# A change to a kernel

A Trainium2 kernel in raw Bass. Each change is traced through the code before it is run; then its result is given, and at the end why.

## The inputs

From the reference program:

~~~python
kernel_name = 'mk_decoder_preln_d2_seqx_r4_e1f229'
~~~

The reference program's inputs, by name, type and shape:

~~~text
x: float32 [8, 512, 256]
ctx_1024: float32 [8, 64, 256]
mask_Bx1xSxS2_bk1: bool [8, 1, 512, 64]
L0_attn_w_q: float32 [256, 1024]
L0_attn_w_k: float32 [256, 1024]
L0_attn_w_v: float32 [256, 1024]
L0_attn_w_proj: float32 [1024, 256]
L0_attn_b_proj: float32 [256]
L0_attn_ln_gamma: float32 [256]
L0_attn_ln_beta: float32 [256]
L0_xattn_Wq: float32 [256, 256]
L0_xattn_bq: float32 [256]
L0_xattn_Wk: float32 [256, 256]
L0_xattn_bk: float32 [256]
L0_xattn_Wv: float32 [256, 256]
L0_xattn_bv: float32 [256]
L0_ffn_W1: float32 [8, 1024, 256]
L0_ffn_b1: float32 [8, 1024]
L0_ffn_W2: float32 [8, 256, 1024]
L0_ffn_b2: float32 [8, 256]
L1_attn_gate_norm_w: float32 [256]
L1_attn_gate_in_norm_w: float32 [256]
L1_attn_gate_w: float32 [8, 256]
L1_attn_gp_norm_w: float32 [8, 256]
L1_attn_gp_w: float32 [8, 1024, 256]
L1_attn_dp_norm_w: float32 [8, 512]
L1_attn_dp_w: float32 [8, 256, 512]
L1_xattn_Wq: float32 [256, 256]
L1_xattn_bq: float32 [256]
L1_xattn_Wk: float32 [256, 256]
L1_xattn_bk: float32 [256]
L1_xattn_Wv: float32 [256, 256]
L1_xattn_bv: float32 [256]
L1_xattn_Wo: float32 [256, 256]
L1_xattn_bo: float32 [256]
L1_ffn_w1: float32 [1024, 256]
L1_ffn_b1: float32 [1024]
L1_ffn_w2: float32 [256, 1024]
L1_ffn_b2: float32 [256]
~~~

## The kernel

This version passes the check below. Parts that the changes do not touch are left out, as marked.

~~~python
from contextlib import ExitStack
import numpy as np
import concourse.bass as bass
from concourse import mybir
F32 = mybir.dt.float32
F16 = mybir.dt.float16
BF16 = mybir.dt.bfloat16
I32 = mybir.dt.int32
U32 = mybir.dt.uint32
U8 = mybir.dt.uint8
ALU = mybir.AluOpType
ACT = mybir.ActivationFunctionType
AX = mybir.AxisListType
RMAX = bass.bass_isa.ReduceOp.max
RADD = bass.bass_isa.ReduceOp.add
N_LAYERS = 6
P = 128
B, S, D = 8, 512, 256
TT = S // P
NT = B * TT
DC = D // P
SK = 64
# ... lines 23 to 27 left out
        self.X = self.sb("X", [P, NT + TT, D], F32)
        self.ident = self.sb("ident", [P, P], F32)
        self.ident16 = self.sb("ident16", [P, P], BF16)
        self.ones_row = self.sb("ones_row", [1, P], F32)
        self.ps = ctx.enter_context(nc.psum_tensor("ps", [P, 8, 512], F32))
# ... lines 33 to 38 left out
class LayerNorm:
# ... lines 40 to 44 left out
        self.half = core.sb(f"{tag}_half", [P, TT], F32, ctx)
        self.rstd = core.sb(f"{tag}_rstd", [P, TT], F32, ctx)
        self.tmp = core.sb(f"{tag}_tmp", [P, TT], F32, ctx)
    def statistics(self, dve, rows):
        nc = self.core.nc
        for t in range(TT):
            nc.vector.bn_stats(self.stats[:, t, :], rows(t))
        dve.drain()
        for t in range(TT):
            nc.vector.bn_aggr(self.mean_var[:, t, :], self.stats[:, t, :])
        dve.drain()
    def inverse_root(self, dve):
        nc = self.core.nc
        nc.vector.tensor_scalar(self.var[:], self.mean_var[:, :, 1], self.eps, None, ALU.add)
        dve.drain()
        rsqrt(nc, dve, self.rstd[:], self.var[:], self.half[:], self.tmp[:])
    def normalise(self, nc, t, out, row):
        return nc.vector.tensor_scalar(out, row, self.mean_var[:, t, 0:1], self.rstd[:, t:t + 1],
                                       ALU.subtract, ALU.mult)
# ... lines 64 to 76 left out
def load_block(core, x):
    nc = core.nc
    with ExitStack() as ctx:
        loaded = core.sem("stream_loaded")
        blank = core.sem("constants_blank")
        made = core.sem("constants_made")
        with nc.Block() as block:
# ... lines 84 to 96 left out
            def _(pool):
                nc.gpsimd.memset(core.ident[:], 0.0).then_inc(blank, 1)
                pool.wait_ge(blank, 1)
                nc.gpsimd.affine_select(out=core.ident[:], in_=core.ident[:], compare_op=ALU.not_equal, fill=1.0,
                                        base=0, pattern=[[-1, P]], channel_multiplier=1).then_inc(made, 1)
# ... lines 102 to 112 left out
def self_attention(core, w_q, w_k, w_v, w_proj, b_proj, gamma, beta):
    nc, X, ps, ident = core.nc, core.X, core.ps, core.ident
    H, HD = 16, 64
    HH = H * HD
    HC = HH // P
    KT = TT
    ROWS_UP, PROD_DOWN = 2.0 ** 8, 2.0 ** -16
    TOP_DOWN = 2.0 ** -15
    PROBS_UP = 8 * float(np.log(2.0))
    with ExitStack() as ctx:
# ... lines 123 to 126 left out
        wp = sb("wp", [P, HC, D])
        bias, gam, bet = (sb(n, [P, D]) for n in ("bias", "gam", "bet"))
        peak, peak_all = sb("peak", [P, 3]), sb("peak_all", [P, 3])
        power, up, down = sb("power", [P, 3], I32), sb("up", [P, 3], I32), sb("down", [P, 3], I32)
        s_scale, probs_up = sb("s_scale", [P, 1]), sb("probs_up", [P, 1])
        ln = LayerNorm(core, ctx, "a_ln", 1e-5)
        ln_y = LayerNorm(core, ctx, "a_lny", 1e-6)
# ... lines 134 to 136 left out
        qT, kT = sb("qT", [P, 2, HC, S], F16), sb("kT", [P, 2, HC, S], F16)
        v_hi = sb("v_hi", [P, KT, H, HD + 1], F16)
        v_lo = sb("v_lo", [P, KT, H, HD], F16)
        probs = sb("probs", [P, 2, KT, S])
        p_hi, p_lo = sb("p_hi", [P, 2, KT, S], F16), sb("p_lo", [P, 2, KT, S], F16)
        top = sb("top", [P, 3, TT])
        ident_down = sb("ident_down", [P, P])
        neg_up = sb("neg_up", [P, P], F16)
        diag = sb("diag", [P, 3, TT, P], F16)
        inv = sb("inv", [P, TT])
        o = sb("o", [P, TT, HH])
        oT = sb("oT", [P, 2, HC, P])
        w_in = [probs[:, 0].rearrange("p k q -> p (k q)"), probs[:, 1].rearrange("p k q -> p (k q)"),
                o[:, 0:2, :].rearrange("p t n -> p (t n)")]
        loaded = lasting("loaded")
        peaked, peaks_all, w_split = sem("peaked"), sem("peaks_all"), sem("w_split")
        xn_rows, xn_kept = sem("xn_rows"), sem("xn_kept")
        turned, xnT_hi, xnT_made = sem("turned"), sem("xnT_hi"), sem("xnT_made")
        proj_full, proj_hi, proj_made = sem("proj_full"), sem("proj_hi"), sem("proj_made")
        y_based = sem("y_based")
        max_full, max_taken, max_ready = sem("max_full"), sem("max_taken"), sem("max_ready")
        diag_ready = sem("diag_ready")
        st_full, st_taken, probs_ready, p_made = sem("st_full"), sem("st_taken"), sem("probs_ready"), sem("p_made")
        av_full, av_taken = sem("av_full"), sem("av_taken")
        oT_full, oT_full_dve, oT_act, oT_dve = sem("oT_full"), sem("oT_full_dve"), sem("oT_act"), sem("oT_dve")
        out_full, out_taken = sem("out_full"), sem("out_taken")
        z_ready = sem("z_ready")
        MAX0, ST0, AV, MISC = 0, 2, 6, 7
        GROUPS = 2 * HC + 2 * TT
        PARTS = ((0, 0), (0, 1), (1, 0))
        TURN_AT = (9, 11)
        with nc.Block() as block:
            @block.sync
            def _(sp):
                for dst, src in zip(w_in, (w_q, w_k, w_v)):
                    sp.dma_start(dst.rearrange("p (c n) -> p c n", n=HH), src.rearrange("(c p) n -> p c n", p=P)).then_inc(loaded, 16)
                sp.dma_start(wp[:], w_proj.rearrange("(c p) n -> p c n", p=P)).then_inc(loaded, 16)
# ... lines 174 to 200 stand in the diff
                                place = dict(start=(n == c == 0), stop=(n == len(PARTS) - 1 and c == DC - 1))
                                if g < 2 * HC:
                                    w = (wq, wk)[g % 2]
                                    last = nc.tensor.matmul(slot, w[:, i, c, (g // 2) * P:(g // 2 + 1) * P], xnT[:, j, c, :], **place)
                                else:
                                    t, half = divmod(g - 2 * HC, 2)
# ... lines 207 to 254 stand in the diff
                        pe.wait_ge(diag_ready, 1)
                        pe.sem_inc(diag_ready, -1)
                        key_scores(h, 0)
                        if h + 2 < H:
                            row_scores(h + 2, 1)
# ... lines 260 to 315 stand in the diff
                        slot = ps[:, ST0 + g % 4, :]
                        if g < 2 * HC:
                            dst = (qT, kT)[g % 2][:, 0, g // 2, :]
                        else:
                            t, half = divmod(g - 2 * HC, 2)
# ... lines 321 to 326 stand in the diff
                            act.sem_inc(st_full, -1)
                            scores = ps[:, ST0 + 2 * half:ST0 + 2 * half + 2, :]
                            part = slice(2 * half, 2 * half + 2)
                            nc.scalar.activation(p_hi[:, h % 2, part, :], scores, ACT.Exp, bias=probs_up[:], scale=s_scale[:])
# ... lines 331 to 343 stand in the diff
                    for t in tiles:
                        ln.normalise(nc, t, xn[:, t, :], X[:, b * TT + t, :])
                def rows_made():
                    dve.drain().then_inc(xn_rows, 1)
                    dve.drain().then_inc(xn_kept, 1)
                def turn_rest(c):
                    dve.wait_ge(xnT_hi, 1)
# ... lines 351 to 356 stand in the diff
                nc.vector.tensor_scalar(ident_down[:], ident[:], TOP_DOWN, None, ALU.mult)
                ln.statistics(dve, lambda t: X[:, t, :])
                ln.inverse_root(dve)
                normalise(0, range(TT))
                rows_made()
                dve.wait_ge(loaded, 16 * 7)
                for i in range(3):
                    nc.vector.tensor_reduce(peak[:, i:i + 1], w_in[i], AX.X, ALU.max, apply_absolute_value=True)
                dve.drain().then_inc(peaked, 1)
                for c in range(DC):
                    turn_rest(c)
                dve.wait_ge(peaks_all, 1)
                dve.sem_inc(peaks_all, -1)
                nc.vector.tensor_scalar(peak_all[:], peak_all[:], 2.0 ** -100, None, ALU.max)
                dve.drain()
                nc.vector.tensor_scalar(power[:], peak_all[:].bitcast(I32), 23, None, ALU.arith_shift_right)
                dve.drain()
                nc.vector.tensor_scalar(up[:], power[:], -1.0, 2.0 * 127 + 11, ALU.mult, ALU.add)
                nc.vector.tensor_scalar(down[:], power[:], -3.0, None, ALU.add)
                dve.drain()
                nc.vector.tensor_scalar(up[:], up[:], 23, None, ALU.logical_shift_left)
                nc.vector.tensor_scalar(down[:], down[:], 23, None, ALU.logical_shift_left)
                dve.drain()
                w_up, w_down = up[:].bitcast(F32), down[:].bitcast(F32)
                nc.vector.scalar_tensor_tensor(out=s_scale[:], in0=w_down[:, 0:1], scalar=HD ** -0.5, in1=w_down[:, 1:2],
                                               op0=ALU.mult, op1=ALU.mult)
                nc.vector.tensor_scalar(wp[:], wp[:], w_down[:, 2:3], None, ALU.mult)
                flat = lambda w, i: w[:, i].rearrange("p c n -> p (c n)")
                for i, w in enumerate((wq, wk, wv)):
                    nc.vector.tensor_scalar(flat(w, 0), w_in[i], w_up[:, i:i + 1], None, ALU.mult)
                dve.drain()
                for i, w in enumerate((wq, wk, wv)):
# ... lines 389 to 497 stand in the diff
                    seq = X[:, bass.ds(b * TT, TT), :]
                    nc.gpsimd.tensor_tensor(seq, seq, each(bet), ALU.add)
# ... lines 500 to 507 stand in the diff
        self.ln = LayerNorm(core, ctx, f"{tag}_ln", 1e-5)
        self.xn = core.sb(f"{tag}_xn", [P, TT, D], F32, ctx)
        self.xnT = core.sb(f"{tag}_xnT", [P, DC, S], F32, ctx)
        self.rows_made = core.sem(f"{tag}_rows_made", ctx)
        self.turned = core.sem(f"{tag}_turned", ctx)
        self.turned_out = core.sem(f"{tag}_turned_out", ctx)
    def rows(self, dve, b):
        ln, X = self.ln, self.core.X
        ln.statistics(dve, lambda t: X[:, b * TT + t, :])
        ln.inverse_root(dve)
        for t in range(TT):
            ln.normalise(self.core.nc, t, self.xn[:, t, :], X[:, b * TT + t, :])
        dve.drain().then_inc(self.rows_made, 1)
    def turn(self, pe):
        nc, ps = self.core.nc, self.core.ps
        pe.wait_ge(self.rows_made, 1)
        pe.sem_inc(self.rows_made, -1)
        for c in range(DC):
# ... lines 526 to 528 left out
            for t in range(TT):
                last = nc.tensor.transpose(ps[:, self.bank, t * P:(t + 1) * P],
                                           self.xn[:, t, c * P:(c + 1) * P], self.core.ident[:])
# ... lines 532 to 534 left out
    def turn_out(self, act):
        for c in range(DC):
            act.wait_ge(self.turned, 1)
            act.sem_inc(self.turned, -1)
            self.core.nc.scalar.activation(self.xnT[:, c, :], self.core.ps[:, self.bank, :],
                                           ACT.Copy).then_inc(self.turned_out, 1)
def cross_attention(core, context, w_q, b_q, w_k, b_k, w_v, b_v):
    nc, X, ps, ident = core.nc, core.X, core.ps, core.ident
    KEYS = B * SK
    CT = KEYS // P
    with ExitStack() as ctx:
# ... lines 546 to 550 left out
        peak, peak_all, step, per_step = (sb(n, [P, 3]) for n in ("peak", "peak_all", "step", "per_step"))
# ... lines 552 to 555 left out
        kT, wk_all = sb("kT", [P, DC, KEYS]), sb("wk_all", [P, DC, KEYS])
        bk_row = sb("bk_row", [1, KEYS])
        v = sb("v", [SK, B, D])
        top, sums, inv = (sb(n, [P, TT]) for n in ("top", "sums", "inv"))
        probs = sb("probs", [P, TT, SK])
        probsT = sb("probsT", [SK, S])
        loaded = lasting("loaded")
        peak_ready, peaks_all = sem("peak_ready"), sem("peaks_all")
        w_round, pre_full, pre_out, v_full, v_out = (sem(n) for n in ("w_round", "pre_full", "pre_out", "v_full", "v_out"))
        sc_full, less_top, exp_done, exp_pe = (sem(n) for n in ("sc_full", "less_top", "exp_done", "exp_pe"))
        pT_full, pT_out, out_full, out_done = (sem(n) for n in ("pT_full", "pT_out", "out_full", "out_done"))
        with nc.Block() as block:
            @block.sync
            def _(sp):
# ... lines 570 to 572 left out
                for dst, src in ((bq_col, b_q), (bk_col, b_k)):
                    for c in range(DC):
                        sp.dma_start(dst[:, c:c + 1], src[c * P:(c + 1) * P].unsqueeze(1)).then_inc(loaded, 16)
# ... lines 576 to 578 left out
            def _(pool):
                pool.wait_ge(peak_ready, 1)
                pool.sem_inc(peak_ready, -1)
                nc.gpsimd.partition_all_reduce(peak_all[:], peak[:], P, RMAX).then_inc(peaks_all, 1)
            @block.vector
            def _(dve):
# ... lines 585 to 589 left out
                dve.wait_ge(peaks_all, 1)
                dve.sem_inc(peaks_all, -1)
# ... lines 592 to 605 left out
                with dve.Fori(0, B) as b:
# ... lines 607 to 611 left out
                    nc.vector.tensor_tensor(probs[:], scores, top[:].unsqueeze(2).broadcast_to([P, TT, SK]),
                                            ALU.subtract).then_inc(less_top, 1)
# ... lines 614 to 620 left out
                    for t in range(TT):
                        dve.wait_ge(out_full, 1)
                        dve.sem_inc(out_full, -1)
# ... lines 624 to 628 left out
            def _(pe):
# ... lines 630 to 672 left out
                with pe.Fori(0, B) as b:
# ... lines 674 to 689 left out
                    for t in range(TT):
                        nc.tensor.matmul(ps[:, 2 + t, 0:D], probsT[:, t * P:(t + 1) * P], v[:, b, :],
                                         start=True, stop=True).then_inc(out_full, 1)
# ... lines 693 to 695 left out
            def _(act):
                act.wait_ge(loaded, 16 * 9)
                for c in range(DC):
                    act.wait_ge(pre_full, 1)
                    act.sem_inc(pre_full, -1)
                    nc.scalar.activation(cT[:, c, :], ps[:, c, :], ACT.Copy).then_inc(pre_out, 1)
# ... lines 702 to 704 left out
                nc.scalar.activation(wqT[:].rearrange("p c n -> p (c n)"), ps[:, 2, :], ACT.Copy).then_inc(pre_out, 1)
                for m in range(DC):
                    act.wait_ge(pre_full, 1)
                    act.sem_inc(pre_full, -1)
                    nc.scalar.activation(kT[:, m, :], ps[:, 3 + m, :], ACT.Identity, bias=bk_col[:, m:m + 1]).then_inc(pre_out, 1)
                for m in range(DC):
                    act.wait_ge(pre_full, 1)
                    act.sem_inc(pre_full, -1)
                    nc.scalar.activation(wk_all[:, m, :], ps[:, m, :], ACT.Copy).then_inc(pre_out, 1)
                act.wait_ge(pre_full, 1)
                act.sem_inc(pre_full, -1)
                nc.scalar.activation(bk_row[:], ps[0:1, 2, :], ACT.Copy).then_inc(pre_out, 1)
                with act.Fori(0, B) as b:
                    act.wait_ge(less_top, 1)
                    act.sem_inc(less_top, -1)
                    nc.scalar.activation(probs[:], probs[:], ACT.Exp, scale=D ** -0.5).then_inc(exp_done, 1)
# ... lines 721 to 724 left out
                    nc.scalar.activation(probsT[:], ps[0:SK, 1, :], ACT.Copy).then_inc(pT_out, 1)
def linear_pair(core, w_1, b_1, w_2, b_2):
    nc, X, ps, ident = core.nc, core.X, core.ps, core.ident
    F = 1024
    FC = F // P
    with ExitStack() as ctx:
# ... lines 731 to 745 left out
        out_full, out_done = sem("out_full"), sem("out_done")
        with nc.Block() as block:
            @block.sync
            def _(sp):
                sp.dma_start(b1_rows[:], b_1.rearrange("g (c p) -> (g c) p", p=P)).then_inc(b_loaded, 16)
                sp.dma_start(b2_row[:], b_2.unsqueeze(0)).then_inc(b_loaded, 16)
# ... lines 752 to 763 left out
            def _(pe):
                pe.wait_ge(b_loaded, 32)
                nc.tensor.transpose(ps[:, 0, 0:B * FC], b1_rows[:], ident[0:B * FC, 0:B * FC]).then_inc(b1_full, 1)
# ... lines 767 to 769 left out
                with pe.Fori(0, B // 2) as pair:
                    for j in range(2):
# ... lines 772 to 798 left out
                        for t in range(TT):
# ... lines 800 to 802 left out
                            nc.tensor.matmul(ps[:, t, 0:D], core.ones_row[:], bias[:], start=False,
                                             stop=True).then_inc(out_full, 1)
# ... lines 805 to 809 left out
            def _(act):
                ahead.turn_out(act)
                with act.Fori(0, B // 2) as pair:
                    for j in range(2):
                        for i in range(2):
                            act.wait_ge(w2T_full, 1)
                            act.sem_inc(w2T_full, -1)
                            nc.scalar.activation(w2T[:, 2 * i:2 * i + 2, :].rearrange("p c h -> p (c h)"), ps[:, i, :],
                                                 ACT.Copy).then_inc(w2T_act, 1)
                        for m in range(DC):
                            act.wait_ge(wT_full, 1)
                            act.sem_inc(wT_full, -1)
                            nc.scalar.activation(wT[:, m, :], ps[:, 4 + m, 0:D], ACT.Copy).then_inc(wT_out, 1)
# ... lines 823 to 849 left out
def quantise_rows(nc, dve, rows, peak, step, per_step, out, scale_tile):
    nc.vector.tensor_reduce(peak, rows, AX.X, ALU.max, apply_absolute_value=True)
# ... lines 852 to 859 left out
    for t in range(TT):
        part, factor = scale_tile(t)
# ... lines 862 to 864 left out
def experts(core, gate_norm, gate_in_norm, gate_w, up_norm, up_w, down_norm, down_w):
    nc, X, ps, ident, ident16 = core.nc, core.X, core.ps, core.ident, core.ident16
    E, I, K = 8, 512, 2
# ... lines 868 to 872 left out
    OC, IC = O // P, I // P
# ... lines 874 to 876 left out
    with ExitStack() as outer:
        slot = core.sb("m_slot", [P, K, NT], U32, outer)
        share = core.sb("m_share", [P, K, NT], F32, outer)
        with ExitStack() as ctx:
# ... lines 881 to 888 left out
            value, half, tmp, rstd = (sb(n, [P, NT]) for n in ("value", "half", "tmp", "rstd"))
# ... lines 890 to 901 left out
            top, sums, ones_col = sb("top", [P, NT]), sb("sums", [P, NT]), sb("ones_col", [P, NT])
            before = sb("before", [P, NT, E])
# ... lines 904 to 1364 left out
def masked_attention(core, context, mask, w_q, b_q, w_k, b_k, w_v, b_v, w_o, b_o):
    nc, X, ps, ident = core.nc, core.X, core.ps, core.ident
    H = 16
    HD = D // H
    HPC = P // HD
    KEYS = B * SK
    CT = KEYS // P
    PC = H * SK // P
    with ExitStack() as ctx:
# ... lines 1374 to 1384 left out
        kT = sb("kT", [P, DC, KEYS])
        k_blocks = sb("k_blocks", [P, DC, HPC, KEYS])
        v_blocks = sb("v_blocks", [P, B, D])
        qT = sb("qT", [P, DC, S])
        s = sb("s", [P, 2, H, SK])
        top, sums, inv = sb("top", [P, 2, H]), sb("sums", [P, H]), sb("inv", [P, H])
        pT = sb("pT", [P, PC, P])
        o, oT = sb("o", [P, D]), sb("oT", [P, DC, P])
        loaded, made = lasting("loaded"), sem("made")
# ... lines 1394 to 1397 left out
        pT_full, pT_out, av_full, o_made = (sem(n) for n in ("pT_full", "pT_out", "av_full", "o_made"))
        oT_full, oT_out, out_full, out_done = (sem(n) for n in ("oT_full", "oT_out", "out_full", "out_done"))
        SC, PT, AV, OT, OUT = 0, 2, 4, 5, 6
# ... lines 1401 to 1598 left out
    nc, X, ps, ident, ident16 = core.nc, core.X, core.ps, core.ident, core.ident16
# ... lines 1600 to 1607 left out
        ln = LayerNorm(core, ctx, "q_ln", 1e-5)
# ... lines 1609 to 1626 left out
        loaded = lasting("loaded")
# ... lines 1628 to 1630 left out
        rows_made, rows_used, xT_done = sem("rows_made"), sem("rows_used"), sem("xT_done")
# ... lines 1632 to 1636 left out
        h_full, z_made, h8_made, z_used, out_full, out_taken = (sem(n) for n in ("h_full", "z_made", "h8_made", "z_used", "out_full", "out_taken"))
# ... lines 1638 to 1891 left out
~~~

## The check

Each version is built for the chip and then run in the instruction-level simulator with its race detector on. The run must end, and the outputs must be finite and agree with the reference within bounds. A version can fail by a data race, a semaphore race, a deadlock, NaN or inf, wrong values, a read of memory that it has not written, or a refusal by the build. The simulator fills memory that was never written with NaN and refuses most reads of bytes that still belong to an earlier tile. The race detector takes semaphore waits and drains, with what follows from them, as order. Queue order serves between TensorE's matmuls and transposes, except in the row-tile case below; on another engine it does not order a compute instruction's write after an earlier compute instruction's read, whatever the distance. It also counts as data races, when nothing orders them, two engines on one PSUM bank and 32-partition quadrant, reads included; two matmuls from different row tiles of one tiling mode into one bank and quadrant; and two Pool instructions in which different Q7 cores both read or both write the same 16 partitions, the cores being counted from each operand's start partition. A wait on an engine's compute instruction covers its earlier compute instructions. Most reads of SBUF or PSUM bytes last written under another tensor's name are refused, padding included.

## Change 1, to the kernel above

~~~diff
--- before.py
+++ after.py
@@ -174,27 +174,88 @@
                 for dst, src in ((bias, b_proj), (gam, gamma), (bet, beta)):
                     sp.dma_start(dst[:], row_of(src)).then_inc(loaded, 16)
                 sp.wait_ge(loaded, 16 * 7)
+            TURN_HEADS = {6: 0, 8: 1, 10: 2, 12: 3}
+            PROJECT = {8: 0, 10: 1, 12: 2, 14: 3}
+            ADD_Y = {9: 0, 11: 1, 13: 2, 15: 3}
+            FIRST_MAXIMA = {16: (0, 0), 18: (0, 1), 20: (1, 0), 22: (1, 1)}
             @block.tensor
             def _(pe):
                 def turn_rows(c):
                     for t in range(TT):
                         last = nc.tensor.transpose(ps[:, MISC, t * P:(t + 1) * P], xn[:, t, c * P:(c + 1) * P], ident[:])
                     last.then_inc(turned, 1)
-                pe.wait_ge(xn_rows, 1)
-                pe.sem_inc(xn_rows, -1)
-                turn_rows(0)
-                pe.wait_ge(xnT_made, 1)
-                pe.sem_inc(xnT_made, -1)
-                turn_rows(1)
-                pe.wait_ge(w_split, 1)
-                pe.sem_inc(w_split, -1)
-                with pe.Fori(0, B) as b:
+                def row_scores(h, half):
+                    r, c = (h % 2) * HD, h // 2
+                    if h or half:
+                        pe.wait_ge(max_taken, 1)
+                        pe.sem_inc(max_taken, -1)
+                    for i in range(2):
+                        t = 2 * half + i
+                        last = nc.tensor.matmul(ps[:, MAX0 + i, :], qT[r:r + HD, 0, c, t * P:(t + 1) * P],
+                                                kT[r:r + HD, 0, c, :], start=True, stop=True)
+                    last.then_inc(max_full, 1)
+                def key_scores(h, half):
+                    r, c = (h % 2) * HD, h // 2
+                    if h:
+                        pe.wait_ge(st_taken, 1)
+                        pe.sem_inc(st_taken, -1)
+                    for k in (2 * half, 2 * half + 1):
+                        for n, (i, j) in enumerate(PARTS):
+                            nc.tensor.matmul(ps[:, ST0 + k, :], kT[r:r + HD, i, c, k * P:(k + 1) * P], qT[r:r + HD, j, c, :],
+                                             start=(n == 0), stop=False)
+                        last = nc.tensor.matmul(ps[:, ST0 + k, :], neg_up[:],
+                                                diag[:, h % 3].rearrange("p t q -> p (t q)"), start=False, stop=True)
+                    last.then_inc(st_full, 1)
+                def values(h):
+                    pe.wait_ge(p_made, 2)
+                    pe.sem_inc(p_made, -2)
+                    if h:
+                        pe.wait_ge(av_taken, 1)
+                        pe.sem_inc(av_taken, -1)
+                    for t in range(TT):
+                        at = t * (HD + 1)
+                        for k in range(KT):
+                            hi, lo = (part[:, h % 2, k, t * P:(t + 1) * P] for part in (p_hi, p_lo))
+                            nc.tensor.matmul(ps[:, AV, at:at + HD + 1], hi, v_hi[:, k, h, :], start=(k == 0), stop=False)
+                            nc.tensor.matmul(ps[:, AV, at:at + HD], hi, v_lo[:, k, h, :], start=False, stop=False)
+                            last = nc.tensor.matmul(ps[:, AV, at:at + HD + 1], lo, v_hi[:, k, h, :], start=False,
+                                                    stop=(k == KT - 1))
+                    last.then_inc(av_full, 1)
+                def turn_heads(t):
+                    if t:
+                        pe.wait_ge(oT_act, 1)
+                        pe.sem_inc(oT_act, -1)
+                        pe.wait_ge(oT_dve, 1)
+                        pe.sem_inc(oT_dve, -1)
+                    for c in range(HC):
+                        last = nc.tensor.transpose(ps[:, MAX0 + c // 4, (c % 4) * P:(c % 4 + 1) * P],
+                                                   o[:, t, c * P:(c + 1) * P], ident[:])
+                        if c == 3:
+                            last.then_inc(oT_full, 1)
+                    last.then_inc(oT_full_dve, 1)
+                def project(t):
+                    if t == TT - 1:
+                        pe.wait_ge(oT_act, 1)
+                        pe.sem_inc(oT_act, -1)
+                        pe.wait_ge(oT_dve, 1)
+                        pe.sem_inc(oT_dve, -1)
+                    if t >= 2:
+                        pe.wait_ge(out_taken, 1)
+                        pe.sem_inc(out_taken, -1)
+                    for c in range(HC):
+                        last = nc.tensor.matmul(ps[:, AV + t % 2, 0:D], oT[:, t % 2, c, :], wp[:, c, :],
+                                                start=(c == 0), stop=(c == HC - 1))
+                    last.then_inc(out_full, 1)
+                def products(finish):
                     pe.wait_ge(xnT_made, 1)
                     pe.sem_inc(xnT_made, -1)
                     for g in range(GROUPS):
                         if g >= 4:
                             pe.wait_ge(proj_made, 1)
                             pe.sem_inc(proj_made, -1)
+                        elif g % 2 == 0 and finish:
+                            pe.wait_ge(st_taken, 1)
+                            pe.sem_inc(st_taken, -1)
                         slot = ps[:, ST0 + g % 4, :]
                         for n, (i, j) in enumerate(PARTS):
                             for c in range(DC):
@@ -207,48 +268,25 @@
                                     last = nc.tensor.matmul(slot, xnT[:, i, c, t * P:(t + 1) * P],
                                                             wv[:, j, c, half * 512:(half + 1) * 512], **place)
                         last.then_inc(proj_full, 1)
+                        if finish and g == 3:
+                            values(H - 1)
+                            pe.wait_ge(max_taken, 1)
+                            pe.sem_inc(max_taken, -1)
+                        if finish and g == 5:
+                            pe.wait_ge(av_taken, 1)
+                            pe.sem_inc(av_taken, -1)
+                        if finish and g in TURN_HEADS:
+                            turn_heads(TURN_HEADS[g])
+                        if finish and g in PROJECT:
+                            project(PROJECT[g])
+                        if g in FIRST_MAXIMA:
+                            row_scores(*FIRST_MAXIMA[g])
                     pe.wait_ge(proj_made, 4)
                     pe.sem_inc(proj_made, -4)
-                    def row_scores(h, half):
-                        r, c = (h % 2) * HD, h // 2
-                        if h or half:
-                            pe.wait_ge(max_taken, 1)
-                            pe.sem_inc(max_taken, -1)
-                        for i in range(2):
-                            t = 2 * half + i
-                            last = nc.tensor.matmul(ps[:, MAX0 + i, :], qT[r:r + HD, 0, c, t * P:(t + 1) * P],
-                                                    kT[r:r + HD, 0, c, :], start=True, stop=True)
-                        last.then_inc(max_full, 1)
-                    def key_scores(h, half):
-                        r, c = (h % 2) * HD, h // 2
-                        if h:
-                            pe.wait_ge(st_taken, 1)
-                            pe.sem_inc(st_taken, -1)
-                        for k in (2 * half, 2 * half + 1):
-                            for n, (i, j) in enumerate(PARTS):
-                                nc.tensor.matmul(ps[:, ST0 + k, :], kT[r:r + HD, i, c, k * P:(k + 1) * P], qT[r:r + HD, j, c, :],
-                                                 start=(n == 0), stop=False)
-                            last = nc.tensor.matmul(ps[:, ST0 + k, :], neg_up[:],
-                                                    diag[:, h % 3].rearrange("p t q -> p (t q)"), start=False, stop=True)
-                        last.then_inc(st_full, 1)
-                    def values(h):
-                        pe.wait_ge(p_made, 2)
-                        pe.sem_inc(p_made, -2)
-                        if h:
-                            pe.wait_ge(av_taken, 1)
-                            pe.sem_inc(av_taken, -1)
-                        for t in range(TT):
-                            at = t * (HD + 1)
-                            for k in range(KT):
-                                hi, lo = (part[:, h % 2, k, t * P:(t + 1) * P] for part in (p_hi, p_lo))
-                                nc.tensor.matmul(ps[:, AV, at:at + HD + 1], hi, v_hi[:, k, h, :], start=(k == 0), stop=False)
-                                nc.tensor.matmul(ps[:, AV, at:at + HD], hi, v_lo[:, k, h, :], start=False, stop=False)
-                                last = nc.tensor.matmul(ps[:, AV, at:at + HD + 1], lo, v_hi[:, k, h, :], start=False,
-                                                        stop=(k == KT - 1))
-                        last.then_inc(av_full, 1)
-                    for h in range(2):
-                        row_scores(h, 0)
-                        row_scores(h, 1)
+                    if finish:
+                        pe.wait_ge(out_taken, 2)
+                        pe.sem_inc(out_taken, -2)
+                def heads(more):
                     for h in range(H):
                         if h + 2 < H:
                             row_scores(h + 2, 0)
@@ -260,56 +298,53 @@
                         key_scores(h, 1)
                         if h:
                             values(h - 1)
-                        if h == TURN_AT[0]:
+                        if more and h == TURN_AT[0]:
                             pe.wait_ge(xn_rows, 1)
                             pe.sem_inc(xn_rows, -1)
                             turn_rows(0)
-                        if h == TURN_AT[1]:
+                        if more and h == TURN_AT[1]:
                             pe.wait_ge(xnT_made, 1)
                             pe.sem_inc(xnT_made, -1)
                             turn_rows(1)
-                    pe.wait_ge(st_taken, 2)
-                    pe.sem_inc(st_taken, -2)
-                    values(H - 1)
-                    pe.wait_ge(max_taken, 1)
-                    pe.sem_inc(max_taken, -1)
-                    pe.wait_ge(av_taken, 1)
-                    pe.sem_inc(av_taken, -1)
-                    def turn_heads(t):
-                        for c in range(HC):
-                            last = nc.tensor.transpose(ps[:, MAX0 + c // 4, (c % 4) * P:(c % 4 + 1) * P],
-                                                       o[:, t, c * P:(c + 1) * P], ident[:])
-                            if c == 3:
-                                last.then_inc(oT_full, 1)
-                        last.then_inc(oT_full_dve, 1)
-                    turn_heads(0)
-                    for t in range(TT):
-                        pe.wait_ge(oT_act, 1)
-                        pe.sem_inc(oT_act, -1)
-                        pe.wait_ge(oT_dve, 1)
-                        pe.sem_inc(oT_dve, -1)
-                        if t + 1 < TT:
-                            turn_heads(t + 1)
-                        if t >= 2:
-                            pe.wait_ge(out_taken, 1)
-                            pe.sem_inc(out_taken, -1)
-                        for c in range(HC):
-                            last = nc.tensor.matmul(ps[:, AV + t % 2, 0:D], oT[:, t % 2, c, :], wp[:, c, :],
-                                                    start=(c == 0), stop=(c == HC - 1))
-                        last.then_inc(out_full, 1)
-                    pe.wait_ge(out_taken, 2)
-                    pe.sem_inc(out_taken, -2)
+                pe.wait_ge(xn_rows, 1)
+                pe.sem_inc(xn_rows, -1)
+                turn_rows(0)
                 pe.wait_ge(xnT_made, 1)
                 pe.sem_inc(xnT_made, -1)
+                turn_rows(1)
+                pe.wait_ge(w_split, 1)
+                pe.sem_inc(w_split, -1)
+                products(finish=False)
+                with pe.Fori(0, B - 1) as b:
+                    heads(more=True)
+                    products(finish=True)
+                heads(more=False)
+                pe.wait_ge(st_taken, 2)
+                pe.sem_inc(st_taken, -2)
+                values(H - 1)
+                pe.wait_ge(max_taken, 1)
+                pe.sem_inc(max_taken, -1)
+                pe.wait_ge(av_taken, 1)
+                pe.sem_inc(av_taken, -1)
+                for t in range(TT):
+                    turn_heads(t)
+                    if t:
+                        project(t - 1)
+                project(TT - 1)
+                pe.wait_ge(out_taken, 2)
+                pe.sem_inc(out_taken, -2)
             @block.scalar
             def _(act):
                 def turn_out(c):
                     act.wait_ge(turned, 1)
                     act.sem_inc(turned, -1)
                     nc.scalar.activation(xnT[:, 0, c, :], ps[:, MISC, :], ACT.Copy, scale=ROWS_UP).then_inc(xnT_hi, 1)
-                for c in range(DC):
-                    turn_out(c)
-                with act.Fori(0, B) as b:
+                def copy_heads(t):
+                    act.wait_ge(oT_full, 1)
+                    act.sem_inc(oT_full, -1)
+                    nc.scalar.activation(oT[:, t % 2, 0:4, :], ps[:, MAX0, :].rearrange("p (c q) -> p c q", q=P),
+                                         ACT.Copy).then_inc(oT_act, 1)
+                def products(finish):
                     for g in range(GROUPS):
                         act.wait_ge(proj_full, 1)
                         act.sem_inc(proj_full, -1)
@@ -321,6 +356,9 @@
                             dst = v_hi[:, t, half * 8:(half + 1) * 8, 0:HD]
                             slot = slot.rearrange("p (h d) -> p h d", d=HD)
                         nc.scalar.activation(dst, slot, ACT.Copy, scale=PROD_DOWN).then_inc(proj_hi, 1)
+                        if finish and g in TURN_HEADS:
+                            copy_heads(TURN_HEADS[g])
+                def heads(more):
                     for h in range(H):
                         for half in range(2):
                             act.wait_ge(st_full, 1)
@@ -331,13 +369,17 @@
                             nc.scalar.activation(probs[:, h % 2, part, :], scores, ACT.Exp, bias=probs_up[:],
                                                  scale=s_scale[:]).then_inc(st_taken, 1)
                             act.drain().then_inc(probs_ready, 1)
-                        if h in TURN_AT:
+                        if more and h in TURN_AT:
                             turn_out(TURN_AT.index(h))
-                    for t in range(TT):
-                        act.wait_ge(oT_full, 1)
-                        act.sem_inc(oT_full, -1)
-                        nc.scalar.activation(oT[:, t % 2, 0:4, :], ps[:, MAX0, :].rearrange("p (c q) -> p c q", q=P),
-                                             ACT.Copy).then_inc(oT_act, 1)
+                for c in range(DC):
+                    turn_out(c)
+                products(finish=False)
+                with act.Fori(0, B - 1) as b:
+                    heads(more=True)
+                    products(finish=True)
+                heads(more=False)
+                for t in range(TT):
+                    copy_heads(t)
             @block.vector
             def _(dve):
                 def normalise(b, tiles):
@@ -351,6 +393,99 @@
                     dve.sem_inc(xnT_hi, -1)
                     nc.vector.scalar_tensor_tensor(out=xnT[:, 1, c, :], in0=ps[:, MISC, :], scalar=ROWS_UP, in1=xnT[:, 0, c, :],
                                                    op0=ALU.mult, op1=ALU.subtract).then_inc(xnT_made, 1)
+                def row_max(h, half):
+                    dve.wait_ge(max_full, 1)
+                    dve.sem_inc(max_full, -1)
+                    nc.vector.tensor_reduce(top[:, h % 3, 2 * half:2 * half + 2], ps[:, MAX0:MAX0 + 2, :],
+                                            AX.X, ALU.max).then_inc(max_taken, 1)
+                    if half:
+                        dve.drain().then_inc(max_ready, 1)
+                def rest(h, half):
+                    dve.wait_ge(probs_ready, 1)
+                    dve.sem_inc(probs_ready, -1)
+                    part = slice(2 * half, 2 * half + 2)
+                    nc.vector.tensor_tensor(p_lo[:, h % 2, part, :], probs[:, h % 2, part, :], p_hi[:, h % 2, part, :],
+                                            ALU.subtract).then_inc(p_made, 1)
+                def divide(h):
+                    dve.wait_ge(av_full, 1)
+                    dve.sem_inc(av_full, -1)
+                    sums = ps[:, AV, 0:TT * (HD + 1)].rearrange("p (t d) -> p t d", d=HD + 1)
+                    nc.vector.reciprocal(inv[:], sums[:, :, HD])
+                    dve.drain()
+                    nc.vector.tensor_tensor(o[:, :, h * HD:(h + 1) * HD], sums[:, :, 0:HD],
+                                            inv[:].unsqueeze(2).broadcast_to([P, TT, HD]), ALU.mult).then_inc(av_taken, 1)
+                def copy_heads(t):
+                    dve.wait_ge(oT_full_dve, 1)
+                    dve.sem_inc(oT_full_dve, -1)
+                    nc.vector.tensor_copy(oT[:, t % 2, 4:8, :],
+                                          ps[:, MAX0 + 1, :].rearrange("p (c q) -> p c q", q=P)).then_inc(oT_dve, 1)
+                def add_y(t):
+                    dve.wait_ge(out_full, 1)
+                    dve.sem_inc(out_full, -1)
+                    nc.vector.tensor_tensor(y[:, t, :], ps[:, AV + t % 2, 0:D], y[:, t, :], ALU.add).then_inc(out_taken, 1)
+                def normalise_y():
+                    for t in range(TT):
+                        ln_y.normalise(nc, t, y[:, t, :], y[:, t, :])
+                    dve.drain().then_inc(z_ready, 1)
+                def products(finish):
+                    for g in range(GROUPS):
+                        if finish and g == 0:
+                            rest(H - 1, 0)
+                        dve.wait_ge(proj_hi, 1)
+                        dve.sem_inc(proj_hi, -1)
+                        slot = ps[:, ST0 + g % 4, :]
+                        if g < 2 * HC:
+                            hi, lo = ((qT, kT)[g % 2][:, i, g // 2, :] for i in range(2))
+                        else:
+                            t, half = divmod(g - 2 * HC, 2)
+                            place = slice(half * 8, (half + 1) * 8)
+                            hi, lo = v_hi[:, t, place, 0:HD], v_lo[:, t, place, :]
+                            slot = slot.rearrange("p (h d) -> p h d", d=HD)
+                        nc.vector.scalar_tensor_tensor(out=lo, in0=slot, scalar=PROD_DOWN, in1=hi, op0=ALU.mult,
+                                                       op1=ALU.subtract).then_inc(proj_made, 1)
+                        if finish and g == 0:
+                            rest(H - 1, 1)
+                            divide(H - 2)
+                        if finish and g == 4:
+                            divide(H - 1)
+                        if finish and g in TURN_HEADS:
+                            copy_heads(TURN_HEADS[g])
+                        if finish and g in ADD_Y:
+                            add_y(ADD_Y[g])
+                        if finish and g == 16:
+                            dve.drain()
+                            ln_y.statistics(dve, lambda t: y[:, t, :])
+                        if finish and g == 18:
+                            ln_y.inverse_root(dve)
+                        if finish and g == 20:
+                            normalise_y()
+                        if g - 1 in FIRST_MAXIMA:
+                            row_max(*FIRST_MAXIMA[g - 1])
+                def heads(b, more):
+                    for h in range(H):
+                        if h >= 1:
+                            rest(h - 1, 0)
+                        if h + 2 < H:
+                            row_max(h + 2, 0)
+                        if h >= 1:
+                            rest(h - 1, 1)
+                        if h >= 2:
+                            divide(h - 2)
+                        if h + 2 < H:
+                            row_max(h + 2, 1)
+                        if more and h == 3:
+                            ln.statistics(dve, lambda t: X[:, (b + 1) * TT + t, :])
+                        if more and h == 4:
+                            ln.inverse_root(dve)
+                        if more and h == 5:
+                            dve.wait_ge(y_based, 1)
+                            dve.sem_inc(y_based, -1)
+                            normalise(b + 1, range(2))
+                        if more and h == 6:
+                            normalise(b + 1, range(2, TT))
+                            rows_made()
+                        if more and h - 1 in TURN_AT:
+                            turn_rest(TURN_AT.index(h - 1))
                 nc.vector.memset(v_hi[:, :, :, HD:HD + 1], 1.0)
                 nc.vector.memset(probs_up[:], PROBS_UP)
                 nc.vector.memset(neg_up[:], -1.0 / TOP_DOWN)
@@ -389,109 +524,41 @@
                     nc.vector.scalar_tensor_tensor(out=flat(w, 1), in0=w_in[i], scalar=w_up[:, i:i + 1], in1=flat(w, 0),
                                                    op0=ALU.mult, op1=ALU.subtract)
                 dve.drain().then_inc(w_split, 1)
-                with dve.Fori(0, B) as b:
-                    for g in range(GROUPS):
-                        dve.wait_ge(proj_hi, 1)
-                        dve.sem_inc(proj_hi, -1)
-                        slot = ps[:, ST0 + g % 4, :]
-                        if g < 2 * HC:
-                            hi, lo = ((qT, kT)[g % 2][:, i, g // 2, :] for i in range(2))
-                        else:
-                            t, half = divmod(g - 2 * HC, 2)
-                            heads = slice(half * 8, (half + 1) * 8)
-                            hi, lo = v_hi[:, t, heads, 0:HD], v_lo[:, t, heads, :]
-                            slot = slot.rearrange("p (h d) -> p h d", d=HD)
-                        nc.vector.scalar_tensor_tensor(out=lo, in0=slot, scalar=PROD_DOWN, in1=hi, op0=ALU.mult,
-                                                       op1=ALU.subtract).then_inc(proj_made, 1)
-                    def row_max(h, half):
-                        dve.wait_ge(max_full, 1)
-                        dve.sem_inc(max_full, -1)
-                        nc.vector.tensor_reduce(top[:, h % 3, 2 * half:2 * half + 2], ps[:, MAX0:MAX0 + 2, :],
-                                                AX.X, ALU.max).then_inc(max_taken, 1)
-                    def rest(h, half):
-                        dve.wait_ge(probs_ready, 1)
-                        dve.sem_inc(probs_ready, -1)
-                        part = slice(2 * half, 2 * half + 2)
-                        nc.vector.tensor_tensor(p_lo[:, h % 2, part, :], probs[:, h % 2, part, :], p_hi[:, h % 2, part, :],
-                                                ALU.subtract).then_inc(p_made, 1)
-                    def divide(h):
-                        dve.wait_ge(av_full, 1)
-                        dve.sem_inc(av_full, -1)
-                        sums = ps[:, AV, 0:TT * (HD + 1)].rearrange("p (t d) -> p t d", d=HD + 1)
-                        nc.vector.reciprocal(inv[:], sums[:, :, HD])
-                        dve.drain()
-                        nc.vector.tensor_tensor(o[:, :, h * HD:(h + 1) * HD], sums[:, :, 0:HD],
-                                                inv[:].unsqueeze(2).broadcast_to([P, TT, HD]), ALU.mult).then_inc(av_taken, 1)
-                    for h in range(2):
-                        row_max(h, 0)
-                        row_max(h, 1)
-                        dve.drain().then_inc(max_ready, 1)
-                    for h in range(H):
-                        if h >= 1:
-                            rest(h - 1, 0)
-                        if h + 2 < H:
-                            row_max(h + 2, 0)
-                        if h >= 1:
-                            rest(h - 1, 1)
-                        if h >= 2:
-                            divide(h - 2)
-                        if h + 2 < H:
-                            row_max(h + 2, 1)
-                            dve.drain().then_inc(max_ready, 1)
-                        if h == 3:
-                            ln.statistics(dve, lambda t: X[:, (b + 1) * TT + t, :])
-                        if h == 4:
-                            ln.inverse_root(dve)
-                        if h == 5:
-                            dve.wait_ge(y_based, 1)
-                            dve.sem_inc(y_based, -1)
-                            normalise(b + 1, range(2))
-                        if h == 6:
-                            normalise(b + 1, range(2, TT))
-                            rows_made()
-                        if h in TURN_AT:
-                            turn_rest(TURN_AT.index(h))
-                    rest(H - 1, 0)
-                    rest(H - 1, 1)
-                    divide(H - 2)
-                    divide(H - 1)
-                    for t in range(TT):
-                        dve.wait_ge(oT_full_dve, 1)
-                        dve.sem_inc(oT_full_dve, -1)
-                        nc.vector.tensor_copy(oT[:, t % 2, 4:8, :],
-                                              ps[:, MAX0 + 1, :].rearrange("p (c q) -> p c q", q=P)).then_inc(oT_dve, 1)
-                        if t:
-                            dve.wait_ge(out_full, 1)
-                            dve.sem_inc(out_full, -1)
-                            nc.vector.tensor_tensor(y[:, t - 1, :], ps[:, AV + (t - 1) % 2, 0:D], y[:, t - 1, :],
-                                                    ALU.add).then_inc(out_taken, 1)
-                    dve.wait_ge(out_full, 1)
-                    dve.sem_inc(out_full, -1)
-                    nc.vector.tensor_tensor(y[:, TT - 1, :], ps[:, AV + (TT - 1) % 2, 0:D], y[:, TT - 1, :],
-                                            ALU.add).then_inc(out_taken, 1)
-                    dve.drain()
-                    ln_y.statistics(dve, lambda t: y[:, t, :])
-                    ln_y.inverse_root(dve)
-                    for t in range(TT):
-                        ln_y.normalise(nc, t, y[:, t, :], y[:, t, :])
-                    dve.drain().then_inc(z_ready, 1)
+                products(finish=False)
+                with dve.Fori(0, B - 1) as b:
+                    heads(b, more=True)
+                    products(finish=True)
+                heads(B - 1, more=False)
+                dve.wait_ge(y_based, 1)
+                dve.sem_inc(y_based, -1)
+                rest(H - 1, 0)
+                rest(H - 1, 1)
+                divide(H - 2)
+                divide(H - 1)
+                for t in range(TT):
+                    copy_heads(t)
+                    if t:
+                        add_y(t - 1)
+                add_y(TT - 1)
+                dve.drain()
+                ln_y.statistics(dve, lambda t: y[:, t, :])
+                ln_y.inverse_root(dve)
+                normalise_y()
             @block.gpsimd
             def _(pool):
-                pool.wait_ge(loaded, 16 * 7)
-                pool.wait_ge(peaked, 1)
-                pool.sem_inc(peaked, -1)
-                nc.gpsimd.partition_all_reduce(peak_all[:], peak[:], P, RMAX).then_inc(peaks_all, 1)
                 each = lambda vec: vec[:].unsqueeze(1).broadcast_to([P, TT, D])
-                with pool.Fori(0, B) as b:
+                def base():
                     pool.wait_ge(xn_kept, 1)
                     pool.sem_inc(xn_kept, -1)
                     nc.gpsimd.tensor_tensor(y[:], xn[:], each(bias), ALU.add).then_inc(y_based, 1)
-                    for h in range(H):
+                def diagonals(hs):
+                    for h in hs:
                         pool.wait_ge(max_ready, 1)
                         pool.sem_inc(max_ready, -1)
                         nc.gpsimd.tensor_tensor(diag[:, h % 3], ident_down[:].unsqueeze(1).broadcast_to([P, TT, P]),
                                                 top[:, h % 3].unsqueeze(2).broadcast_to([P, TT, P]),
                                                 ALU.mult).then_inc(diag_ready, 1)
+                def finish(b):
                     pool.wait_ge(z_ready, 1)
                     pool.sem_inc(z_ready, -1)
                     nc.gpsimd.tensor_tensor(y[:], y[:], each(gam), ALU.mult)
@@ -500,8 +567,19 @@
                     pool.drain()
                     nc.gpsimd.tensor_tensor(seq, seq, y[:], ALU.add)
                     pool.drain()
-                pool.wait_ge(xn_kept, 1)
-                pool.sem_inc(xn_kept, -1)
+                pool.wait_ge(loaded, 16 * 7)
+                pool.wait_ge(peaked, 1)
+                pool.sem_inc(peaked, -1)
+                nc.gpsimd.partition_all_reduce(peak_all[:], peak[:], P, RMAX).then_inc(peaks_all, 1)
+                base()
+                diagonals(range(3))
+                with pool.Fori(0, B - 1) as b:
+                    diagonals(range(3, H))
+                    diagonals(range(3))
+                    finish(b)
+                    base()
+                diagonals(range(3, H))
+                finish(B - 1)
 class LookAhead:
     def __init__(self, core, ctx, tag, bank):
         self.core, self.bank = core, bank
~~~

### Trace

**Step 1. The diff, hunk by hunk.**
- Tables TURN_HEADS, PROJECT, ADD_Y and FIRST_MAXIMA map a group g (0..23, since GROUPS = 16+8) to work of the previous or next sequence.
- PE: helpers are hoisted. `products(finish)` mixes the next sequence's projections (banks 2-5) with values(15) (bank 6), turn_heads (banks 0,1), project (banks 6,7) and row_scores of heads 0,1 (banks 0,1). The loop runs B-1 trips, and a tail finishes sequence 7.
- ACT: `copy_heads` runs after g = 6, 8, 10, 12; turn_out runs only with `more`.
- DVE: rest, divide, copies, add_y, ln_y and row_max are spread over products; turn_rest moves from h = 9, 11 to 10, 12.
- Pool: base, diagonals and finish are re-ordered; diagonals 0..2 of the next sequence precede finish(b).

**Step 2. Score banks 2-5 at the seam.** Could g = 0 overwrite scores that ACT still reads? key_scores waits st_taken for h > 0, so 30 of 32 increments are consumed and two remain. At g = 0 the wait covers (15,0), which is banks 2,3 and so g = 0,1. At g = 2 it covers (15,1), banks 4,5. From g = 4 on, `proj_made` frees each slot. The unguarded key_scores(0) follows `pe.wait_ge(proj_made, 4)`: 20 single waits plus 4 make 24. With finish False no earlier score exists.

**Step 3. Bank 6 and the last heads.** DVE before g = 0: rest(15,0). After g = 0: rest(15,1), divide(14). PE after g = 3: values(15) waits p_made 2, then av_taken for head 14. DVE reaches both after group 0, which needs only PE's group 0, so no circle. divide(15) sits after DVE's g = 4; PE issues g = 4 after values(15), and takes av_taken after g = 5. The sum is 15 + 1 = 16. project(0) into bank 6 comes at g = 8, after that. `inv` is rewritten by divide(15) only after values(15) waited for divide(14), so the same-engine write after read is ordered.

**Step 4. Banks 0,1.** After g = 3 PE waits max_taken for row_scores(15,1). turn_heads(0) follows at g = 6, with `o` complete by the g = 5 wait. turn_heads(1), (2), (3) each wait for both copies of the one before; project(3) at g = 14 waits the fourth pair. Hence row_scores(0,0) at g = 16, which has no wait of its own, finds banks 0,1 free. ACT reads bank 0 while PE writes bank 1, different banks. row_scores(0,1) at g = 18 waits max_taken from row_max(0,0) at DVE's g = 17, which PE's already issued group 17 feeds. The same holds at 20/19 and 22/21, with the last row_max at 23. Heads 0 and 1 lie on row tiles 0 and 64 and share banks, but the max_taken wait separates them.

**Step 5. oT, projection and y.** project(0) at g = 8 follows turn_heads(1), which waited for copy 0; project(1) follows turn_heads(2), project(2) follows turn_heads(3). oT slot 0 is rewritten by copy 2, started by turn_heads(2) at g = 10, after project(0). Slot 1: copy 3 starts from turn_heads(3) at g = 12, after project(1) at 10. project(2) waits out_taken from add_y(0) at DVE's g = 9; project(3) at 14 waits add_y(1) at 11. add_y(3) at 15 needs project(3) after PE's g = 14: PE can get there, needing DVE's g = 12 copies only. The closing wait takes the remaining two, so values(0) in bank 6 and turn_rows in bank 7 (MISC) come later than the readers.

**Step 6. Projection results against readers.** Does g = 0 overwrite qT or kT still in use? ACT writes after proj_full, attached to matmuls behind key_scores(15); the Trainium skill's TensorE page states matmuls complete in program order. v_hi is written from g = 16, after values(15). row_scores(0,·) at g = 16 reads chunk 0, groups 0 and 1; PE has by then passed 13 proj_made waits, covering g = 12 and with it ACT's earlier parts.

**Step 7. top and diag slots (h % 3).** Next row_max(0) writes slot 0, last read by Pool's diagonal 15; PE waited diag_ready for 15 before key_scores(15), then issued row_scores, then max_full. Slots 1 and 2 belong to 13 and 14. diag slot 0 is rewritten after max_ready, which depends on row_scores(0,1) issued after key_scores(15). In a middle trip, row_scores(3,0) at h = 1 follows diag_ready(0) at h = 0.

**Step 8. Does Pool's new order hang?** Pool waits for max_ready of the next h = 2 before finish(b). That increment comes from DVE's next-trip h = 0, which needs PE's row_scores(2,·) and nothing of finish. z_ready is already given at g = 20. Then finish(b), base() (xn_kept from h = 6 of trip b), diagonal 3. DVE's h = 5 waits y_based from that base; PE at h = 3 waits diagonal 3. Pool depends on neither. For b = 6, diagonals 0..2 belong to sequence 7, whose heads run after the loop. Totals: xn_kept 1+7 against base 1+7; y_based 8 against 7 in the loop plus one in the tail; max_ready 16 per sequence.

**Step 9. y and xn.** add_y comes after h = 5's y_based, or the explicit tail wait. base() for b+1 follows finish(b) and its drain, so y is not replaced early. normalise(b+1) overwrites xn after y_based (base b has read it) and after the transposes seen through xnT_hi. X rows written by finish(b) were last read in trip b-1.

**Step 10. DVE hazards within ln_y.** At g = 16 a drain precedes bn_stats over y; statistics drains twice; inverse_root at 18 calls rsqrt, whose lines are left out. The old code ran normalise straight after it, and here group 18 to 20 include row_max's drain at 19, so the order rests on a printed line. In-place normalise follows bn_stats' drain, and z_ready hangs on a drain.

**Step 11. turn_rest moved.** PE at h = 11 waits xnT_made from DVE's h = 10, which needs row_max(12,1) (PE h = 10), divide(8) (values(8), PE h = 9) and ACT's h = 9 turn_out: all earlier. The second one, at h = 12, is taken at the start of products. The start-up also gives two increments for two waits.

**Step 12. Tail.** PE: turn 0, turn 1, project 0, turn 2, project 1, turn 3, project 2, project 3. DVE: copy 0, copy 1, add 0, copy 2, add 1, copy 3, add 2, add 3. project(2) needs add 0; project(3) needs copy 3 and add 1; no circle. Names hold: the slice is renamed `place` because `heads` is now a function. No new tensor or operand form appears.

**Step 13. Weighing.** No fault survives the tracing. The riskiest new access is row_scores(0,0) at g = 16 into banks 0,1 without its own wait, closed by project(3)'s `pe.wait_ge(oT_act, 1)` and `pe.wait_ge(oT_dve, 1)`. The forecast is a pass, with a left-over doubt about an ordering the hidden lines might hold.

Verdict before the run: it passes the check (chance of passing: 87 in 100).

### Result

The version passed the check.

## Why change 1 passed

A near version deadlocked:

~~~text
DeadlockException: Deadlock detected!
simulate(): machine quiescent with 5 timeline(s) still parked — deadlock:
  Core 0: DVE waits for ACT, ACT waits for PE, PE waits for DVE.
  The program has branches, so an instruction said to be still to come may never run.
  Core 0: DVE is stuck at I-4349 (EventSemaphore, just before kernel.py:443): a_proj_hi (Sem113) is 0 and must be >= 1. ACT I-3557 (Activation, kernel.py:357) adds 1 on each pass of its loop, and ACT is stuck in that loop at I-3568; 23 more instructions would add to it.
[cut]
~~~

From that version to this one:

~~~diff
--- before.py
+++ after.py
@@ -273,4 +273,5 @@
                             pe.wait_ge(max_taken, 1)
                             pe.sem_inc(max_taken, -1)
+                        if finish and g == 5:
                             pe.wait_ge(av_taken, 1)
                             pe.sem_inc(av_taken, -1)
~~~

The new `products(finish)` defers the last heads of one sequence into the projections of the next. The tightest place is bank 6 (`AV`). After g = 3 PE issues `values(H - 1)`. DVE runs `divide(H - 1)` only in its g = 4 pass, after waiting `proj_hi` for group 4. That needs ACT's copy of group 4, which needs PE's group-4 matmuls. So PE must issue group 4 before it waits for head 15's `av_taken`. The line `if finish and g == 5:` places that wait after groups 4 and 5, and still before `turn_heads(0)` at g = 6 reads `o`.

The near version lacks that line, so the wait follows directly in the g = 3 branch. There PE waits for `divide(H - 1)`, DVE waits for `proj_hi` of group 4, and ACT waits for `proj_full` of group 4. The message gives this triangle, DVE on ACT, ACT on PE, PE on DVE, with `a_proj_hi` at 0 where 1 is needed. The printed part does not name PE's semaphore or the group; `av_taken` and g = 4 are likely, since only this line differs.

The rule comes from the code: each engine's program runs in order, and a wait must not precede the issue of work its increment depends on.

On a chip. No chip run of this version is shown, and a pass in the simulator leaves that open.

The trace in hindsight. Step 3 decided it: it places group 4 before the `av_taken` wait and `divide(15)` after DVE's g = 4.

Step 1 is false in "turn_out runs only with `more`": ACT also calls `turn_out(c)` at start-up, before `products(finish=False)`.

Step 5 is false in "needing DVE's g = 12 copies only": `project(3)` also waits `oT_act` from ACT and `out_taken` from `add_y(1)` at g = 11; no circle results.

Step 9 is false for b = 0 in "last read in trip b-1": those rows were read before the loop.

Step 10 is false for the tail in "the order rests on a printed line": there `normalise_y()` follows `ln_y.inverse_root(dve)` at once, with no printed drain between, so it rests on the left-out `rsqrt`.

The pass settles the doubt over hidden orderings for the simulator alone.

To carry over. When a tail of one iteration is interleaved with the next one's pipeline, check for each moved wait that the awaited increment does not sit, on its engine, behind work that the waiting engine has yet to issue.
